# Batch-major column order within a chunk, and the third layer's per-sample products split into 32-row matmuls over four PSUM banks

A Trainium2 kernel in raw Bass, reviewed for correctness before it was run.

## The reference

~~~python
import numpy as np
import jax
import jax.numpy as jnp
def _softmax(x, axis=-1):
    return jax.nn.softmax(x, axis=axis)
def _gelu(x):
    return jax.nn.gelu(x, approximate=True)
def _silu(x):
    return jax.nn.silu(x)
def _sigmoid(x):
    return jax.nn.sigmoid(x)
def _layernorm(x, axis=-1, eps=1e-05):
    m = jnp.mean(x, axis=axis, keepdims=True)
    v = jnp.var(x, axis=axis, keepdims=True)
    return (x - m) / jnp.sqrt(v + eps)
def _scatter_add(tgt, idx, src, axis=0):
    return tgt.at[idx].add(src)
def _segment_sum(src, seg, n):
    return jax.ops.segment_sum(src, seg, n)
kernel_name = 'mk_dlrm_tower_d1_rec_r8_1a7abc'
def setup_inputs(seed: int=0):
    np.random.seed(seed)
    _w = jnp.asarray
    def _rec_inputs():
        import jax
        import jax.numpy as jnp
        _tk = jax.random.key(seed)
        dense_ctx = jax.random.normal(jax.random.fold_in(_tk, 190), (512, 16), jnp.float32)
        ids = jnp.stack([jax.random.randint(jax.random.fold_in(_tk, 200 + f), (512,), 0, v, jnp.int32) for f, v in enumerate([12500, 12500, 1250, 1250, 1000, 1000, 1250, 125000, 12500, 1250, 1250, 1000, 1250, 1250, 125000, 1000, 12500, 1250, 1250, 125000, 125000, 1250, 12500, 12500, 125000, 12500, 12500, 12500, 1250, 125000, 12500, 125000, 1000, 1000, 125000, 1250, 125000, 125000, 12500])], axis=1)
        tbl_0 = 0.05 * jax.random.normal(jax.random.fold_in(_tk, 500 + 0), (12500, 16), jnp.float32)
        tbl_1 = 0.05 * jax.random.normal(jax.random.fold_in(_tk, 500 + 1), (12500, 16), jnp.float32)
        tbl_2 = 0.05 * jax.random.normal(jax.random.fold_in(_tk, 500 + 2), (1250, 16), jnp.float32)
        tbl_3 = 0.05 * jax.random.normal(jax.random.fold_in(_tk, 500 + 3), (1250, 16), jnp.float32)
        tbl_4 = 0.05 * jax.random.normal(jax.random.fold_in(_tk, 500 + 4), (1000, 16), jnp.float32)
        tbl_5 = 0.05 * jax.random.normal(jax.random.fold_in(_tk, 500 + 5), (1000, 16), jnp.float32)
        tbl_6 = 0.05 * jax.random.normal(jax.random.fold_in(_tk, 500 + 6), (1250, 16), jnp.float32)
        tbl_7 = 0.05 * jax.random.normal(jax.random.fold_in(_tk, 500 + 7), (125000, 16), jnp.float32)
        tbl_8 = 0.05 * jax.random.normal(jax.random.fold_in(_tk, 500 + 8), (12500, 16), jnp.float32)
        tbl_9 = 0.05 * jax.random.normal(jax.random.fold_in(_tk, 500 + 9), (1250, 16), jnp.float32)
        tbl_10 = 0.05 * jax.random.normal(jax.random.fold_in(_tk, 500 + 10), (1250, 16), jnp.float32)
        tbl_11 = 0.05 * jax.random.normal(jax.random.fold_in(_tk, 500 + 11), (1000, 16), jnp.float32)
        tbl_12 = 0.05 * jax.random.normal(jax.random.fold_in(_tk, 500 + 12), (1250, 16), jnp.float32)
        tbl_13 = 0.05 * jax.random.normal(jax.random.fold_in(_tk, 500 + 13), (1250, 16), jnp.float32)
        tbl_14 = 0.05 * jax.random.normal(jax.random.fold_in(_tk, 500 + 14), (125000, 16), jnp.float32)
        tbl_15 = 0.05 * jax.random.normal(jax.random.fold_in(_tk, 500 + 15), (1000, 16), jnp.float32)
        tbl_16 = 0.05 * jax.random.normal(jax.random.fold_in(_tk, 500 + 16), (12500, 16), jnp.float32)
        tbl_17 = 0.05 * jax.random.normal(jax.random.fold_in(_tk, 500 + 17), (1250, 16), jnp.float32)
        tbl_18 = 0.05 * jax.random.normal(jax.random.fold_in(_tk, 500 + 18), (1250, 16), jnp.float32)
        tbl_19 = 0.05 * jax.random.normal(jax.random.fold_in(_tk, 500 + 19), (125000, 16), jnp.float32)
        tbl_20 = 0.05 * jax.random.normal(jax.random.fold_in(_tk, 500 + 20), (125000, 16), jnp.float32)
        tbl_21 = 0.05 * jax.random.normal(jax.random.fold_in(_tk, 500 + 21), (1250, 16), jnp.float32)
        tbl_22 = 0.05 * jax.random.normal(jax.random.fold_in(_tk, 500 + 22), (12500, 16), jnp.float32)
        tbl_23 = 0.05 * jax.random.normal(jax.random.fold_in(_tk, 500 + 23), (12500, 16), jnp.float32)
        tbl_24 = 0.05 * jax.random.normal(jax.random.fold_in(_tk, 500 + 24), (125000, 16), jnp.float32)
        tbl_25 = 0.05 * jax.random.normal(jax.random.fold_in(_tk, 500 + 25), (12500, 16), jnp.float32)
        tbl_26 = 0.05 * jax.random.normal(jax.random.fold_in(_tk, 500 + 26), (12500, 16), jnp.float32)
        tbl_27 = 0.05 * jax.random.normal(jax.random.fold_in(_tk, 500 + 27), (12500, 16), jnp.float32)
        tbl_28 = 0.05 * jax.random.normal(jax.random.fold_in(_tk, 500 + 28), (1250, 16), jnp.float32)
        tbl_29 = 0.05 * jax.random.normal(jax.random.fold_in(_tk, 500 + 29), (125000, 16), jnp.float32)
        tbl_30 = 0.05 * jax.random.normal(jax.random.fold_in(_tk, 500 + 30), (12500, 16), jnp.float32)
        tbl_31 = 0.05 * jax.random.normal(jax.random.fold_in(_tk, 500 + 31), (125000, 16), jnp.float32)
        tbl_32 = 0.05 * jax.random.normal(jax.random.fold_in(_tk, 500 + 32), (1000, 16), jnp.float32)
        tbl_33 = 0.05 * jax.random.normal(jax.random.fold_in(_tk, 500 + 33), (1000, 16), jnp.float32)
        tbl_34 = 0.05 * jax.random.normal(jax.random.fold_in(_tk, 500 + 34), (125000, 16), jnp.float32)
        tbl_35 = 0.05 * jax.random.normal(jax.random.fold_in(_tk, 500 + 35), (1250, 16), jnp.float32)
        tbl_36 = 0.05 * jax.random.normal(jax.random.fold_in(_tk, 500 + 36), (125000, 16), jnp.float32)
        tbl_37 = 0.05 * jax.random.normal(jax.random.fold_in(_tk, 500 + 37), (125000, 16), jnp.float32)
        tbl_38 = 0.05 * jax.random.normal(jax.random.fold_in(_tk, 500 + 38), (12500, 16), jnp.float32)
        _rk = jax.random.fold_in(_tk, 7)
        W_top1 = 0.05 * jax.random.normal(jax.random.fold_in(_tk, 801), (400, 512), jnp.float32)
        W_top2 = 0.0441942 * jax.random.normal(jax.random.fold_in(_tk, 802), (512, 256), jnp.float32)
        W_top3 = 0.0625 * jax.random.normal(jax.random.fold_in(_tk, 803), (256, 1), jnp.float32)
        b_top1 = jnp.zeros((512,), jnp.float32)
        b_top2 = jnp.zeros((256,), jnp.float32)
        return (dense_ctx, ids, tbl_0, tbl_1, tbl_2, tbl_3, tbl_4, tbl_5, tbl_6, tbl_7, tbl_8, tbl_9, tbl_10, tbl_11, tbl_12, tbl_13, tbl_14, tbl_15, tbl_16, tbl_17, tbl_18, tbl_19, tbl_20, tbl_21, tbl_22, tbl_23, tbl_24, tbl_25, tbl_26, tbl_27, tbl_28, tbl_29, tbl_30, tbl_31, tbl_32, tbl_33, tbl_34, tbl_35, tbl_36, tbl_37, tbl_38, W_top1, b_top1, W_top2, b_top2, W_top3)
    dense_ctx, ids, tbl_0, tbl_1, tbl_2, tbl_3, tbl_4, tbl_5, tbl_6, tbl_7, tbl_8, tbl_9, tbl_10, tbl_11, tbl_12, tbl_13, tbl_14, tbl_15, tbl_16, tbl_17, tbl_18, tbl_19, tbl_20, tbl_21, tbl_22, tbl_23, tbl_24, tbl_25, tbl_26, tbl_27, tbl_28, tbl_29, tbl_30, tbl_31, tbl_32, tbl_33, tbl_34, tbl_35, tbl_36, tbl_37, tbl_38, W_top1, b_top1, W_top2, b_top2, W_top3 = _rec_inputs()
    def _L0_rec_setup():
        import jax, jax.numpy as jnp
        import numpy as np
        B, F0, D = (512, 39, 16)
        CIN = [128, 128, 128]
        def _cin_layer(X0, Xi, W, b):
            H = W.shape[0]
            F0_, Fi = (X0.shape[1], Xi.shape[1])
            Wr = W.reshape(H, F0_, Fi)
            return jnp.einsum('hjk,bjd,bkd->bhd', Wr, X0, Xi) + b[None, :, None]
        key = jax.random.key(seed)
        ks = jax.random.split(key, 4)
        x = jax.random.normal(ks[0], (B, F0, D), dtype=jnp.float32)
        fields = [F0] + CIN
        inp = {'embedded_features': x}
        for i in range(len(CIN)):
            cin = F0 * fields[i]
            cout = fields[i + 1]
            kw = jax.random.fold_in(ks[1], i)
            inp[f'W{i}'] = jax.random.normal(kw, (cout, cin), dtype=jnp.float32) / np.sqrt(cin)
            inp[f'b{i}'] = jnp.zeros((cout,), dtype=jnp.float32)
        return inp
    _L0_rec_all = _L0_rec_setup()
    _L0_rec_in = {k: v for k, v in _L0_rec_all.items() if k in ('W0', 'b0', 'W1', 'b1', 'W2', 'b2')}
    del _L0_rec_all
    return {'dense_ctx': dense_ctx, 'ids': ids, 'tbl_0': tbl_0, 'tbl_1': tbl_1, 'tbl_2': tbl_2, 'tbl_3': tbl_3, 'tbl_4': tbl_4, 'tbl_5': tbl_5, 'tbl_6': tbl_6, 'tbl_7': tbl_7, 'tbl_8': tbl_8, 'tbl_9': tbl_9, 'tbl_10': tbl_10, 'tbl_11': tbl_11, 'tbl_12': tbl_12, 'tbl_13': tbl_13, 'tbl_14': tbl_14, 'tbl_15': tbl_15, 'tbl_16': tbl_16, 'tbl_17': tbl_17, 'tbl_18': tbl_18, 'tbl_19': tbl_19, 'tbl_20': tbl_20, 'tbl_21': tbl_21, 'tbl_22': tbl_22, 'tbl_23': tbl_23, 'tbl_24': tbl_24, 'tbl_25': tbl_25, 'tbl_26': tbl_26, 'tbl_27': tbl_27, 'tbl_28': tbl_28, 'tbl_29': tbl_29, 'tbl_30': tbl_30, 'tbl_31': tbl_31, 'tbl_32': tbl_32, 'tbl_33': tbl_33, 'tbl_34': tbl_34, 'tbl_35': tbl_35, 'tbl_36': tbl_36, 'tbl_37': tbl_37, 'tbl_38': tbl_38, 'W_top1': W_top1, 'b_top1': b_top1, 'W_top2': W_top2, 'b_top2': b_top2, 'W_top3': W_top3, 'L0_rec_W0': _L0_rec_in['W0'], 'L0_rec_b0': _L0_rec_in['b0'], 'L0_rec_W1': _L0_rec_in['W1'], 'L0_rec_b1': _L0_rec_in['b1'], 'L0_rec_W2': _L0_rec_in['W2'], 'L0_rec_b2': _L0_rec_in['b2']}
def reference(dense_ctx, ids, tbl_0, tbl_1, tbl_2, tbl_3, tbl_4, tbl_5, tbl_6, tbl_7, tbl_8, tbl_9, tbl_10, tbl_11, tbl_12, tbl_13, tbl_14, tbl_15, tbl_16, tbl_17, tbl_18, tbl_19, tbl_20, tbl_21, tbl_22, tbl_23, tbl_24, tbl_25, tbl_26, tbl_27, tbl_28, tbl_29, tbl_30, tbl_31, tbl_32, tbl_33, tbl_34, tbl_35, tbl_36, tbl_37, tbl_38, W_top1, b_top1, W_top2, b_top2, W_top3, L0_rec_W0, L0_rec_b0, L0_rec_W1, L0_rec_b1, L0_rec_W2, L0_rec_b2):
    import jax
    import jax.numpy as jnp
    def _L0_rec_ref(embedded_features, W0, b0, W1, b1, W2, b2):
        import jax, jax.numpy as jnp
        import numpy as np
        B, F0, D = (512, 39, 16)
        CIN = [128, 128, 128]
        def _cin_layer(X0, Xi, W, b):
            H = W.shape[0]
            F0_, Fi = (X0.shape[1], Xi.shape[1])
            Wr = W.reshape(H, F0_, Fi)
            return jnp.einsum('hjk,bjd,bkd->bhd', Wr, X0, Xi) + b[None, :, None]
        X0 = embedded_features
        Ws = [(W0, b0), (W1, b1), (W2, b2)]
        Xi = X0
        res = []
        for W, b in Ws:
            Xi = _cin_layer(X0, Xi, W, b)
            res.append(Xi.sum(axis=2))
        return jnp.concatenate(res, axis=1)
    e = jnp.stack([tbl_0[ids[:, 0]], tbl_1[ids[:, 1]], tbl_2[ids[:, 2]], tbl_3[ids[:, 3]], tbl_4[ids[:, 4]], tbl_5[ids[:, 5]], tbl_6[ids[:, 6]], tbl_7[ids[:, 7]], tbl_8[ids[:, 8]], tbl_9[ids[:, 9]], tbl_10[ids[:, 10]], tbl_11[ids[:, 11]], tbl_12[ids[:, 12]], tbl_13[ids[:, 13]], tbl_14[ids[:, 14]], tbl_15[ids[:, 15]], tbl_16[ids[:, 16]], tbl_17[ids[:, 17]], tbl_18[ids[:, 18]], tbl_19[ids[:, 19]], tbl_20[ids[:, 20]], tbl_21[ids[:, 21]], tbl_22[ids[:, 22]], tbl_23[ids[:, 23]], tbl_24[ids[:, 24]], tbl_25[ids[:, 25]], tbl_26[ids[:, 26]], tbl_27[ids[:, 27]], tbl_28[ids[:, 28]], tbl_29[ids[:, 29]], tbl_30[ids[:, 30]], tbl_31[ids[:, 31]], tbl_32[ids[:, 32]], tbl_33[ids[:, 33]], tbl_34[ids[:, 34]], tbl_35[ids[:, 35]], tbl_36[ids[:, 36]], tbl_37[ids[:, 37]], tbl_38[ids[:, 38]]], axis=1)
    z = _L0_rec_ref(e, L0_rec_W0, L0_rec_b0, L0_rec_W1, L0_rec_b1, L0_rec_W2, L0_rec_b2)
    z = z.reshape(z.shape[0], -1)
    h = jnp.concatenate([z, dense_ctx], axis=1)
    h = jnp.maximum(h @ W_top1 + b_top1, 0.0)
    h = jnp.maximum(h @ W_top2 + b_top2, 0.0)
    y = h @ W_top3
    return y
_drawn_inputs = setup_inputs
def setup_inputs(seed=0):
    import zlib
    import numpy as np
    out = dict(_drawn_inputs(seed))
    spreads = {'b_top1': (0.0, 0.1),
     'b_top2': (0.0, 0.1),
     'L0_rec_b0': (0.0, 0.1),
     'L0_rec_b1': (0.0, 0.1),
     'L0_rec_b2': (0.0, 0.1)}
    factors = {'tbl_0': 8.0,
     'tbl_1': 6.044,
     'tbl_2': 5.394,
     'tbl_3': 6.985,
     'tbl_4': 8.0,
     'tbl_5': 8.0,
     'tbl_6': 8.0,
     'tbl_7': 6.726,
     'tbl_8': 8.0,
     'tbl_9': 8.0,
     'tbl_10': 8.0,
     'tbl_11': 7.367,
     'tbl_12': 8.0,
     'tbl_13': 8.0,
     'tbl_14': 4.554,
     'tbl_15': 5.588,
     'tbl_16': 8.0,
     'tbl_17': 8.0,
     'tbl_18': 8.0,
     'tbl_19': 5.905,
     'tbl_20': 7.37,
     'tbl_21': 8.0,
     'tbl_22': 8.0,
     'tbl_23': 8.0,
     'tbl_24': 8.0,
     'tbl_25': 7.112,
     'tbl_26': 6.147,
     'tbl_27': 8.0,
     'tbl_28': 8.0,
     'tbl_29': 8.0,
     'tbl_30': 6.398,
     'tbl_31': 6.661,
     'tbl_32': 8.0,
     'tbl_33': 6.108,
     'tbl_34': 8.0,
     'tbl_35': 7.383,
     'tbl_36': 8.0,
     'tbl_37': 6.614,
     'tbl_38': 8.0,
     'L0_rec_W0': 3.207}
    for name, (base, spread) in spreads.items():
        noise = np.random.default_rng([zlib.crc32(name.encode()), seed]).standard_normal(out[name].shape)
        drawn = base * np.exp(spread * noise) if base else spread * noise
        out[name] = jnp.asarray(drawn.astype(out[name].dtype))
    for name, factor in factors.items():
        out[name] = (out[name] * factor).astype(out[name].dtype)
    return out
~~~

## The kernel before

This version passed the check below.

~~~python
from contextlib import ExitStack
import numpy as np
import concourse.bass as bass
from concourse import mybir
F32 = mybir.dt.float32
I32 = mybir.dt.int32
U32 = mybir.dt.uint32
ALU = mybir.AluOpType
ACT = mybir.ActivationFunctionType
AX = mybir.AxisListType
P = 128
B, F, D, H = 512, 39, 16, 128
FI, FO = 4, -(-F // 4)
FP = FI * FO
CB = P // FI
COLS = CB * D
CHUNKS = B // CB
GB = 8
GROUPS = CB // GB
R0 = F + 1
K0 = 3 * R0
T0 = (F // 2 + 1 + 2) // 3
COPIES = -(-(P + F - 1) // F)
HID1, HID2, DENSE = 512, 256, 16
XT = 4
C_FI, C_B, C_MASK = 0, FI, FI + CB
C_ID = C_MASK + GB
C_ALL = C_ID + P
def steps_with(l0_before):
    steps = []
    for s in range(F):
        if s in l0_before:
            steps.append((0, l0_before.index(s)))
        steps.append((1, s))
    return steps
STEPS_CHUNK0 = steps_with((6, 10, 14, 18, 22, 26, 30))
STEPS_NEXT = steps_with((0, 5, 10, 15, 20, 25, 30))
STEPS_LAST = [(1, s) for s in range(F)]
STEPS_FIRST = [(0, t) for t in range(T0)]
NSTEP = len(STEPS_NEXT)
RING = 10
W2_PART = F // (CHUNKS - 3)
PRODS = 4
assert len(STEPS_CHUNK0) == NSTEP == F + T0
TURN_AFTER, LAY_AFTER, X0T_AFTER, G_AFTER = 2, 12, 18, (8, 15, 21, 26)
def first_step(c):
    return T0 + NSTEP * c
def last_l0(steps):
    return steps.index((0, T0 - 1))
def slot_uses(c, i):
    slot = i % RING
    return (slot < T0) + c * len(range(slot, NSTEP, RING)) + i // RING + 1
def steps_until_free(c, i, ring):
    slot = i % ring
    if i >= ring:
        return first_step(c) + i - ring + 1
    if isinstance(c, int) and c == 0:
        return range(slot, T0, ring)[-1] + 1 if slot < T0 else 0
    return first_step(c - 1) + range(slot, NSTEP, ring)[-1] + 1
def wait_done(engine, semaphore, count):
    if not (isinstance(count, int) and count <= 0):
        engine.wait_ge(semaphore, count)
def build(nc, a):
    ctx = ExitStack()
    with ctx:
        def sb(name, shape, dt=F32):
            return ctx.enter_context(nc.sbuf_tensor(name, shape, dt))
        def ps(name, shape=(P, 512), dt=F32):
            return ctx.enter_context(nc.psum_tensor(name, list(shape), dt))
        def sem(name):
            return ctx.enter_context(nc.semaphore(name))
        const = sb("const", [P, C_ALL])
        rows = sb("rows", [P, CHUNKS, FO], I32)
        first_row = sb("first_row", [P, FO], I32)
        emb = sb("emb", [P, 2, FO * D])
        wide = sb("wide", [P, D, FP])
        x0 = sb("x0", [FP, COLS])
        x0t = sb("x0t", [P, XT, GROUPS * F])
        w0 = sb("w0", [K0, T0, H])
        w0ab = sb("w0ab", [K0, 2, T0 * H])
        w1 = sb("w1", [P, F, H])
        w2 = sb("w2", [P, F, H])
        x0a = sb("x0a", [K0, COLS])
        tiles = sb("tiles", [P, RING, COLS])
        x1 = sb("x1", [P, 2, COLS])
        x2 = sb("x2", [P, COLS])
        x2t = sb("x2t", [P, GROUPS, H])
        diag = sb("diag", [P, GROUPS, GB, F])
        prod = sb("prod", [P, PRODS, COLS])
        gram = sb("gram", [P, F, B])
        z = sb("z", [P, 3, B])
        wt1 = sb("wt1", [P, 3, HID1])
        wt1d = sb("wt1d", [DENSE, HID1])
        dense = sb("dense", [DENSE, B])
        wt2 = sb("wt2", [P, HID1 // P, HID2])
        wt3 = sb("wt3", [P, HID2 // P])
        bias = sb("bias", [P, 3])
        bias2d = sb("bias2d", [P, 1])
        bt1 = sb("bt1", [P, HID1 // P])
        bt2 = sb("bt2", [P, HID2 // P])
        y = sb("y", [1, B])
        h1, h2 = tiles[:, 0:4, :], tiles[:, 4:6, :]
        scratch = nc.dram_tensor("x0_rows", (CHUNKS, COPIES * F, COLS), F32, kind="Internal").ap()
        acc0, acc1 = ps("acc0"), ps("acc1")
        misc0, misc1 = ps("misc0"), ps("misc1")
        gps = [ps("gps0"), ps("gps1")]
        hid_ps = [ps("hid_ps0"), ps("hid_ps1")]
        ids_in, const_in, w0_in, w1_in, w2_in = (sem(n) for n in ("ids_in", "const_in", "w0_in", "w1_in", "w2_in"))
        bias_in, mlp_in, out_done = sem("bias_in"), sem("mlp_in"), sem("out_done")
        gathered = [sem(f"gathered{i}") for i in range(2)]
        tile_in = [sem(f"tile_in{i}") for i in range(RING)]
        bias2d_ready = sem("bias2d_ready")
        w0_ready = sem("w0_ready")
        rows_ready = sem("rows_ready")
        wide_ready = sem("wide_ready")
        lay_done, x0_ready = sem("lay_done"), sem("x0_ready")
        scratch_in = sem("scratch_in")
        x0a_in = sem("x0a_in")
        prod_ready = sem("prod_ready")
        main_done = sem("main_done")
        x1_ready, x2_ready = sem("x1_ready"), sem("x2_ready")
        x0t_done, x0t_ready = sem("x0t_done"), sem("x0t_ready")
        diag_ready = sem("diag_ready")
        x2t_done, x2t_ready = sem("x2t_done"), sem("x2t_ready")
        g_done, g_ready = sem("g_done"), sem("g_ready")
        z_sums = sem("z_sums")
        tail_mm, tail_act = sem("tail_mm"), sem("tail_act")
        def ring(buf, c):
            return buf[:, bass.ds(c & 1, 1), :].rearrange("p c n -> p (c n)")
        def chunk_rows(c):
            return scratch[bass.ds(c, 1), :, :].rearrange("c r n -> (c r) n")
        block = ctx.enter_context(nc.Block())
        @block.sync
        def _(sp):
            def load_x0a(c):
                for u in range(3):
                    sp.dma_start(x0a[u * R0:(u + 1) * R0, :], chunk_rows(c)[0:R0, :]).then_inc(x0a_in, 16)
            def load_tile(layer, k, c, slot):
                m, shift = (P, k) if layer else (K0, 3 * k)
                sp.dma_start(tiles[0:m, slot, :], chunk_rows(c)[shift:shift + m, :]).then_inc(tile_in[slot], 16)
            def chunk(c, steps, nxt):
                for i, (layer, k) in enumerate(steps):
                    if isinstance(c, int) and c == 0 and (layer, k) == (0, 0):
                        sp.wait_ge(scratch_in, 2 * 16)
                        load_x0a(1)
                    wait_done(sp, prod_ready, steps_until_free(c, i, RING))
                    load_tile(layer, k, c if layer else c + 1, i % RING)
                if nxt:
                    ready, free = 16 * (c + 3), first_step(c) + last_l0(steps) + 1
                    if not isinstance(c, int):
                        free = sp.to_reg(free)
                    sp.wait_ge(scratch_in, ready)
                    sp.wait_ge(prod_ready, free)
                    load_x0a(c + 2)
            sp.dma_start(rows[:, :, :], a["ids"]).then_inc(ids_in, 16)
            sp.dma_start(first_row[:, :], a["first_row"]).then_inc(ids_in, 16)
            sp.dma_start(const[:, :], a["const"]).then_inc(const_in, 16)
            sp.dma_start(w0ab[:, :, :], a["w0ab"]).then_inc(w0_in, 16)
            for i in range(3):
                sp.dma_start(bias[:, i:i + 1], a[f"b{i}"].rearrange("(p o) -> p o", o=1)).then_inc(bias_in, 16)
            sp.dma_start(w1[:, :, :], a["w1"]).then_inc(w1_in, 16)
            sp.wait_ge(scratch_in, 16)
            load_x0a(0)
            for i in range(T0):
                load_tile(0, i, 0, i)
            chunk(0, STEPS_CHUNK0, True)
            with sp.Fori(1, CHUNKS - 2) as c:
                sp.dma_start(w2[:, bass.ds((c - 1) * W2_PART, W2_PART), :],
                             a["w2"][:, bass.ds((c - 1) * W2_PART, W2_PART), :]).then_inc(w2_in, 16)
                chunk(c, STEPS_NEXT, True)
            chunk(CHUNKS - 2, STEPS_NEXT, False)
            sp.dma_start(wt1[:, :, :], a["W_top1"][0:3 * H, :].rearrange("(i p) n -> p i n", p=P)).then_inc(mlp_in, 16)
            sp.dma_start(wt1d[:, :], a["W_top1"][3 * H:, :]).then_inc(mlp_in, 16)
            sp.dma_start(dense[:, :], a["dense_t"]).then_inc(mlp_in, 16)
            sp.dma_start(wt2[:, :, :], a["W_top2"].rearrange("(i p) n -> p i n", p=P)).then_inc(mlp_in, 16)
            sp.dma_start(wt3[:, :], a["w_top3"]).then_inc(mlp_in, 16)
            sp.dma_start(bt1[:, :], a["b_top1"]).then_inc(mlp_in, 16)
            sp.dma_start(bt2[:, :], a["b_top2"]).then_inc(mlp_in, 16)
            chunk(CHUNKS - 1, STEPS_LAST, False)
            sp.wait_ge(tail_act, 8)
            sp.dma_start(a["out"].rearrange("b o -> o b"), y[:, :]).then_inc(out_done, 16)
            sp.wait_ge(out_done, 16)
        @block.gpsimd
        def _(pool):
            def gather(c, buf):
                for fo in range(FO):
                    pool.indirect_dma_start(
                        emb[:, buf, fo * D:(fo + 1) * D], None, a["tables"],
                        bass.IndirectOffsetOnAxis(ap=rows[:, c, fo:fo + 1].bitcast(U32), axis=0),
                    ).then_inc(gathered[buf], 16)
            def widen(c, buf):
                pool.wait_ge(gathered[buf], 16 * FO * (c // 2 + 1))
                if c:
                    pool.wait_ge(lay_done, c)
                e = emb[:, buf, :].rearrange("p (f d o) -> p d f o", d=D, o=1).to_broadcast([P, D, FO, FI])
                mask = const[:, C_FI:C_FI + FI].rearrange("p (d f o) -> p d f o", d=1, f=1)
                pool.tensor_tensor(wide[:, :, :].rearrange("p d (f o) -> p d f o", o=FI), e,
                                   mask.to_broadcast([P, D, FO, FI]), ALU.mult).then_inc(wide_ready, 1)
            pool.wait_ge(ids_in, 2 * 16)
            base = first_row[:, :].rearrange("p (o f) -> p o f", o=1).to_broadcast([P, CHUNKS, FO])
            pool.tensor_tensor(rows[:, :, :], rows[:, :, :], base, ALU.add).then_inc(rows_ready, 1)
            pool.wait_ge(rows_ready, 1)
            gather(0, 0)
            pool.wait_ge(const_in, 16)
            for c in range(CHUNKS):
                if c == 0:
                    widen(0, 0)
                if c + 1 < CHUNKS:
                    wait_done(pool, wide_ready, c)
                    gather(c + 1, (c + 1) % 2)
                if c:
                    widen(c, c % 2)
        @block.tensor
        def _(pe):
            def lay_out(c):
                pe.wait_ge(wide_ready, c + 1)
                for d in range(D):
                    mm = pe.matmul(misc1[0:FP, d * CB:(d + 1) * CB], wide[:, d, :], const[:, C_B:C_B + CB],
                                   start=True, stop=True)
                mm.then_inc(lay_done, 1)
            def turn_x0(c):
                pe.wait_ge(x0_ready, c + 1)
                for g in range(GROUPS):
                    mm = pe.matmul(misc1[:, g * F:(g + 1) * F], x0[0:F, g * P:(g + 1) * P],
                                   const[0:F, C_ID:C_ID + F], start=True, stop=True)
                mm.then_inc(x0t_done, 1)
            def turn_x2():
                for g in range(GROUPS):
                    mm = pe.transpose(misc0[:, g * H:(g + 1) * H], x2[:, g * P:(g + 1) * P],
                                      const[:, C_ID:C_ID + P])
                mm.then_inc(x2t_done, 1)
            def contract(layer, k, buf):
                if layer:
                    mm = pe.matmul(acc1[:, :], w1[:, k, :], prod[:, buf, :], start=(k == 0), stop=(k == F - 1))
                else:
                    mm = pe.matmul(acc0[:, :], w0[:, k, :], prod[0:K0, buf, :], start=(k == 0), stop=(k == T0 - 1))
                mm.then_inc(main_done, 1)
            def gram_group(c, g):
                if g == 0:
                    pe.wait_ge(x2t_ready, c + 1)
                    pe.wait_ge(diag_ready, c + 1)
                wait_done(pe, g_ready, GROUPS * c if g < 2 else GROUPS * c + g - 1)
                pe.matmul(gps[g % 2][:, 0:GB * F], x2t[:, g, :],
                          diag[:, g, :, :].rearrange("p b j -> p (b j)"), start=True, stop=True).then_inc(g_done, 1)
            def chunk(c, steps, prev, lay):
                for i, (layer, k) in enumerate(steps):
                    pe.wait_ge(prod_ready, first_step(c) + i + 1)
                    if layer and k == 0 and prev:
                        pe.wait_ge(x2_ready, c)
                    if not layer and k == 0:
                        pe.wait_ge(x1_ready, c + 1)
                    contract(layer, k, i % PRODS)
                    if not layer:
                        continue
                    if prev and k == TURN_AFTER:
                        pe.wait_ge(x2_ready, c)
                        wait_done(pe, x2t_ready, c - 1)
                        turn_x2()
                    if k == 1 and not prev:
                        pe.wait_ge(x0t_ready, 1)
                        lay_out(1)
                        turn_x0(1)
                    if lay and k == LAY_AFTER:
                        pe.wait_ge(x0t_ready, c + 2)
                        lay_out(c + 2)
                    if lay and k == X0T_AFTER:
                        turn_x0(c + 2)
                    if prev and k in G_AFTER:
                        gram_group(c - 1, G_AFTER.index(k))
            pe.wait_ge(const_in, 16)
            lay_out(0)
            turn_x0(0)
            pe.wait_ge(w0_ready, 1)
            for i in range(T0):
                pe.wait_ge(prod_ready, i + 1)
                contract(0, i, i % PRODS)
            pe.wait_ge(w1_in, 16)
            chunk(0, STEPS_CHUNK0, False, True)
            chunk(1, STEPS_NEXT, True, True)
            with pe.Fori(2, CHUNKS - 2) as c:
                chunk(c, STEPS_NEXT, True, True)
            chunk(CHUNKS - 2, STEPS_NEXT, True, False)
            chunk(CHUNKS - 1, STEPS_LAST, True, False)
            pe.wait_ge(x2_ready, CHUNKS)
            turn_x2()
            for g in range(GROUPS):
                gram_group(CHUNKS - 1, g)
            pe.wait_ge(w2_in, 16 * (F // W2_PART))
            pe.wait_ge(g_ready, GROUPS * CHUNKS)
            for j in range(F):
                mm = pe.matmul(acc1[:, :], w2[:, j, :], gram[:, j, :], start=(j == 0), stop=(j == F - 1))
            mm.then_inc(tail_mm, 1)
            pe.wait_ge(mlp_in, 7 * 16)
            pe.wait_ge(z_sums, 2 * CHUNKS)
            hid = [acc0, misc0, misc1, gps[0]]
            for m in range(HID1 // P):
                cols = slice(m * P, (m + 1) * P)
                pe.matmul(hid[m][:, :], wt1[:, 0, cols], z[:, 0, :], start=True, stop=False)
                pe.matmul(hid[m][:, :], wt1[:, 1, cols], z[:, 1, :], start=False, stop=False)
                pe.matmul(hid[m][:, :], wt1d[:, cols], dense[:, :], start=False, stop=False)
            pe.wait_ge(tail_act, 1)
            for m in range(HID1 // P):
                cols = slice(m * P, (m + 1) * P)
                pe.matmul(hid[m][:, :], wt1[:, 2, cols], z[:, 2, :], start=False, stop=True).then_inc(tail_mm, 1)
            hid2 = hid_ps
            for i in range(HID1 // P):
                pe.wait_ge(tail_act, 2 + i)
                for m in range(HID2 // P):
                    mm = pe.matmul(hid2[m][:, :], wt2[:, i, m * P:(m + 1) * P], h1[:, i, :],
                                   start=(i == 0), stop=(i == HID1 // P - 1))
                    if i == HID1 // P - 1:
                        mm.then_inc(tail_mm, 1)
            for i in range(HID2 // P):
                pe.wait_ge(tail_act, 6 + i)
                mm = pe.matmul(acc1[0:1, :], wt3[:, i:i + 1], h2[:, i, :],
                               start=(i == 0), stop=(i == HID2 // P - 1))
            mm.then_inc(tail_mm, 1)
        @block.vector
        def _(dve):
            def multiply(layer, c, slot, buf):
                m = P if layer else K0
                other = ring(x1, c) if layer else x0a[:, :]
                dve.tensor_tensor(prod[0:m, buf, :], tiles[0:m, slot, :], other, ALU.mult).then_inc(prod_ready, 1)
            def sum_dims(layer, c, src):
                dve.tensor_reduce(z[:, layer, bass.ds(c * CB, CB)].rearrange("p (g b) -> p g b", g=GROUPS),
                                  src.rearrange("p (g d b) -> p g b d", g=GROUPS, d=D), AX.X,
                                  ALU.add).then_inc(z_sums, 1)
            def block_diagonal(c):
                dve.wait_ge(x0t_ready, c + 1)
                wait_done(dve, g_done, GROUPS * c)
                turned = x0t[:, bass.ds(c & (XT - 1), 1), :].rearrange("p c (g o j) -> p (c g) o j", g=GROUPS, o=1)
                mask = const[:, C_MASK:C_MASK + GB].rearrange("p (g b o) -> p g b o", g=1, o=1)
                dve.tensor_tensor(diag[:, :, :, :], turned.to_broadcast([P, GROUPS, GB, F]),
                                  mask.to_broadcast([P, GROUPS, GB, F]), ALU.mult).then_inc(diag_ready, 1)
            def chunk(c, steps, prev):
                for i, (layer, k) in enumerate(steps):
                    if layer and k == 0:
                        dve.wait_ge(x1_ready, c + 1)
                    if not layer and k == 0:
                        dve.wait_ge(x0a_in, 3 * 16 * (c + 2))
                    dve.wait_ge(tile_in[i % RING], 16 * slot_uses(c, i))
                    dve.wait_ge(main_done, steps_until_free(c, i, PRODS))
                    multiply(layer, c, i % RING, i % PRODS)
                    if layer and k == 2 and prev:
                        block_diagonal(c - 1)
                    if layer and k == 3 and prev:
                        dve.wait_ge(x2_ready, c)
                        sum_dims(1, c - 1, x2[:, :])
                    if layer and k == 5:
                        sum_dims(0, c, ring(x1, c))
            dve.wait_ge(w0_in, 16)
            dve.tensor_tensor(w0[:, :, :].rearrange("p s h -> p (s h)"), w0ab[:, 0], w0ab[:, 1],
                              ALU.add).then_inc(w0_ready, 1)
            dve.wait_ge(const_in, 16)
            dve.wait_ge(x0a_in, 3 * 16)
            for i in range(T0):
                dve.wait_ge(tile_in[i], 16)
                wait_done(dve, main_done, i - PRODS + 1)
                multiply(0, -1, i, i % PRODS)
            chunk(0, STEPS_CHUNK0, False)
            chunk(1, STEPS_NEXT, True)
            with dve.Fori(2, CHUNKS - 1) as c:
                chunk(c, STEPS_NEXT, True)
            chunk(CHUNKS - 1, STEPS_LAST, True)
            block_diagonal(CHUNKS - 1)
            dve.wait_ge(x2_ready, CHUNKS)
            sum_dims(1, CHUNKS - 1, x2[:, :])
        @block.scalar
        def _(act):
            def evacuate_layout(c):
                act.wait_ge(lay_done, c + 1)
                if isinstance(c, int) and c == 0:
                    pass
                else:
                    act.wait_ge(x0t_done, c)
                    act.wait_ge(scratch_in, 16 * c)
                act.activation(x0[:, :].rearrange("p (g d b) -> p g d b", g=GROUPS, d=D),
                               misc1[0:FP, :].rearrange("p (d g b) -> p g d b", d=D, b=GB),
                               ACT.Copy).then_inc(x0_ready, 1)
                act.wait_ge(x0_ready, c + 1)
                act.dma_start(chunk_rows(c).rearrange("(u j) n -> j u n", u=COPIES),
                              x0[0:F, :].rearrange("p (u n) -> p u n", u=1).to_broadcast([F, COPIES, COLS]),
                              ).then_inc(scratch_in, 16)
            def evacuate_x0t(c):
                act.wait_ge(x0t_done, c + 1)
                act.activation(x0t[:, bass.ds(c & (XT - 1), 1), :].rearrange("p c n -> p (c n)"),
                               misc1[:, 0:GROUPS * F], ACT.Copy).then_inc(x0t_ready, 1)
            def evacuate_x1(c, steps_done):
                act.wait_ge(main_done, steps_done)
                act.activation(ring(x1, c), acc0[:, :], ACT.Identity,
                               bias=bias[:, 0:1]).then_inc(x1_ready, 1)
            def evacuate_x2(c):
                act.wait_ge(main_done, first_step(c + 1) if not isinstance(c, int) or c < CHUNKS - 1
                            else first_step(c) + len(STEPS_LAST))
                wait_done(act, x2t_done, c)
                wait_done(act, z_sums, 2 * c)
                act.activation(x2[:, :], acc1[:, :], ACT.Identity, bias=bias[:, 1:2]).then_inc(x2_ready, 1)
            def evacuate_x2t(c):
                act.wait_ge(x2t_done, c + 1)
                act.activation(x2t[:, :, :].rearrange("p g h -> p (g h)"), misc0[:, :],
                               ACT.Copy).then_inc(x2t_ready, 1)
            def evacuate_gram(c, g):
                act.wait_ge(g_done, GROUPS * c + g + 1)
                act.activation(gram[:, :, bass.ds(c * CB + g * GB, GB)],
                               gps[g % 2][:, 0:GB * F].rearrange("p (b j) -> p j b", b=GB),
                               ACT.Copy).then_inc(g_ready, 1)
            def chunk(c, prev, nxt, lay):
                if prev:
                    evacuate_x2(c - 1)
                    evacuate_x2t(c - 1)
                    evacuate_gram(c - 1, 0)
                if lay:
                    evacuate_layout(c + 2)
                if prev:
                    evacuate_gram(c - 1, 1)
                if lay:
                    evacuate_x0t(c + 2)
                if prev:
                    evacuate_gram(c - 1, 2)
                    evacuate_gram(c - 1, 3)
                if nxt:
                    evacuate_x1(c + 1, first_step(c) + last_l0(STEPS_NEXT if prev else STEPS_CHUNK0) + 1)
            act.wait_ge(bias_in, 3 * 16)
            act.mul(bias2d[:, :], bias[:, 2:3], float(D)).then_inc(bias2d_ready, 1)
            evacuate_layout(0)
            evacuate_x0t(0)
            evacuate_x1(0, T0)
            evacuate_layout(1)
            evacuate_x0t(1)
            chunk(0, False, True, True)
            chunk(1, True, True, True)
            with act.Fori(2, CHUNKS - 2) as c:
                chunk(c, True, True, True)
            chunk(CHUNKS - 2, True, True, False)
            chunk(CHUNKS - 1, True, False, False)
            evacuate_x2(CHUNKS - 1)
            evacuate_x2t(CHUNKS - 1)
            for g in range(GROUPS):
                evacuate_gram(CHUNKS - 1, g)
            act.wait_ge(tail_mm, 1)
            act.wait_ge(bias2d_ready, 1)
            act.activation(z[:, 2, :], acc1[:, :], ACT.Identity, bias=bias2d[:, 0:1]).then_inc(tail_act, 1)
            act.wait_ge(mlp_in, 7 * 16)
            for m, src in enumerate([acc0, misc0, misc1, gps[0]]):
                act.wait_ge(tail_mm, 2 + m)
                act.activation(h1[:, m, :], src[:, :], ACT.Relu, bias=bt1[:, m:m + 1]).then_inc(tail_act, 1)
            for m, src in enumerate(hid_ps):
                act.wait_ge(tail_mm, 6 + m)
                act.activation(h2[:, m, :], src[:, :], ACT.Relu, bias=bt2[:, m:m + 1]).then_inc(tail_act, 1)
            act.wait_ge(tail_mm, 8)
            act.activation(y[:, :], acc1[0:1, :], ACT.Copy).then_inc(tail_act, 1)
def constants():
    pack = np.zeros((P, C_ALL), np.float32)
    for row in range(P):
        pack[row, C_FI + row // CB] = 1.0
        pack[row, C_B + row % CB] = 1.0
        pack[row, C_MASK + row % GB] = 1.0
        pack[row, C_ID + row] = 1.0
    return pack
def layer0_layout(w):
    w = w.reshape(H, F, F)
    pair = np.zeros((K0, 2, T0, H), np.float32)
    i = np.arange(F)
    for tile in range(T0):
        for u in range(3):
            shift = 3 * tile + u
            if shift > F // 2:
                continue
            pair[R0 * u:R0 * u + F, 0, tile] = w[:, i, (i + shift) % F].T
            if shift:
                pair[R0 * u:R0 * u + F, 1, tile] = w[:, (i + shift) % F, i].T
    return pair.reshape(K0, 2, T0 * H)
def kernel(**inputs):
    import concourse.bacc as bacc
    from concourse.bass_utils import run_bass_kernel_spmd
    def host(name):
        return np.ascontiguousarray(np.asarray(inputs[name]))
    k = np.arange(P)
    w1 = host("L0_rec_W1").reshape(H, F, H)
    tables = [host(f"tbl_{f}") for f in range(F)]
    starts = np.cumsum([0] + [len(t) for t in tables])
    field = np.minimum(np.arange(FP), F - 1).reshape(FO, FI)
    arrays = {
        "tables": np.concatenate(tables),
        "ids": host("ids").reshape(CHUNKS, CB, F)[:, :, field].transpose(3, 1, 0, 2).reshape(P, CHUNKS, FO),
        "first_row": np.repeat(starts[field.T].astype(np.int32), CB, axis=0),
        "const": constants(),
        "w0ab": layer0_layout(host("L0_rec_W0")),
        "w1": np.stack([w1[:, (k + s) % F, k].T for s in range(F)], axis=1),
        "w2": host("L0_rec_W2").reshape(H, F, H).transpose(2, 1, 0),
        "b0": host("L0_rec_b0"), "b1": host("L0_rec_b1"), "b2": host("L0_rec_b2"),
        "W_top1": host("W_top1"), "W_top2": host("W_top2"),
        "dense_t": host("dense_ctx").T,
        "w_top3": host("W_top3").reshape(HID2 // P, P).T,
        "b_top1": host("b_top1").reshape(HID1 // P, P).T,
        "b_top2": host("b_top2").reshape(HID2 // P, P).T,
    }
    nc = bacc.Bacc("TRN2", target_bir_lowering=False, num_devices=1)
    aps = {}
    for name in arrays:
        arrays[name] = np.ascontiguousarray(arrays[name])
        aps[name] = nc.dram_tensor(f"in_{name}", arrays[name].shape, mybir.dt.from_np(arrays[name].dtype),
                                   kind="ExternalInput").ap()
    aps["out"] = nc.dram_tensor("out_y", (B, 1), F32, kind="ExternalOutput").ap()
    build(nc, aps)
    r = run_bass_kernel_spmd(nc, [{f"in_{n}": v for n, v in arrays.items()}], core_ids=[0])
    return r.results[0]["out_y"]
~~~

## The change

The columns of a chunk are reordered from group, dimension, sample to sample, dimension, so that each 32-partition quadrant of a transposed group holds exactly two samples. The block-diagonal operand then needs two sample blocks instead of eight. Each group's product becomes four K=32 matmuls on separate row groups of the array, and quadrant `i` always writes bank `gps[i]`. One signal per chunk announces all sixteen products, ScalarE evacuates four banks, and the second MLP layer reuses two of those banks in place of dedicated ones.

~~~diff
--- before.py
+++ after.py
@@ -14,18 +14,21 @@
 FP = FI * FO
 CB = P // FI
 COLS = CB * D
 CHUNKS = B // CB
-GB = 8
+GB = P // D
+QUAD = 32
+QB = QUAD // D
+QUADS = P // QUAD
 GROUPS = CB // GB
 R0 = F + 1
 K0 = 3 * R0
 T0 = (F // 2 + 1 + 2) // 3
 COPIES = -(-(P + F - 1) // F)
 HID1, HID2, DENSE = 512, 256, 16
 XT = 4
 C_FI, C_B, C_MASK = 0, FI, FI + CB
-C_ID = C_MASK + GB
+C_ID = C_MASK + QB
 C_ALL = C_ID + P
 def steps_with(l0_before):
     steps = []
     for s in range(F):
@@ -41,9 +44,9 @@
 RING = 10
 W2_PART = F // (CHUNKS - 3)
 PRODS = 4
 assert len(STEPS_CHUNK0) == NSTEP == F + T0
-TURN_AFTER, LAY_AFTER, X0T_AFTER, G_AFTER = 2, 12, 18, (8, 15, 21, 26)
+TURN_AFTER, LAY_AFTER, X0T_AFTER, G_AFTER = 2, 12, 18, 7
 def first_step(c):
     return T0 + NSTEP * c
 def last_l0(steps):
     return steps.index((0, T0 - 1))
@@ -84,9 +87,9 @@
         tiles = sb("tiles", [P, RING, COLS])
         x1 = sb("x1", [P, 2, COLS])
         x2 = sb("x2", [P, COLS])
         x2t = sb("x2t", [P, GROUPS, H])
-        diag = sb("diag", [P, GROUPS, GB, F])
+        diag = sb("diag", [P, GROUPS, QB, F])
         prod = sb("prod", [P, PRODS, COLS])
         gram = sb("gram", [P, F, B])
         z = sb("z", [P, 3, B])
         wt1 = sb("wt1", [P, 3, HID1])
@@ -102,10 +105,9 @@
         h1, h2 = tiles[:, 0:4, :], tiles[:, 4:6, :]
         scratch = nc.dram_tensor("x0_rows", (CHUNKS, COPIES * F, COLS), F32, kind="Internal").ap()
         acc0, acc1 = ps("acc0"), ps("acc1")
         misc0, misc1 = ps("misc0"), ps("misc1")
-        gps = [ps("gps0"), ps("gps1")]
-        hid_ps = [ps("hid_ps0"), ps("hid_ps1")]
+        gps = [ps(f"gps{i}") for i in range(QUADS)]
         ids_in, const_in, w0_in, w1_in, w2_in = (sem(n) for n in ("ids_in", "const_in", "w0_in", "w1_in", "w2_in"))
         bias_in, mlp_in, out_done = sem("bias_in"), sem("mlp_in"), sem("out_done")
         gathered = [sem(f"gathered{i}") for i in range(2)]
         tile_in = [sem(f"tile_in{i}") for i in range(RING)]
@@ -234,22 +236,26 @@
                     mm = pe.matmul(acc1[:, :], w1[:, k, :], prod[:, buf, :], start=(k == 0), stop=(k == F - 1))
                 else:
                     mm = pe.matmul(acc0[:, :], w0[:, k, :], prod[0:K0, buf, :], start=(k == 0), stop=(k == T0 - 1))
                 mm.then_inc(main_done, 1)
-            def gram_group(c, g):
-                if g == 0:
-                    pe.wait_ge(x2t_ready, c + 1)
-                    pe.wait_ge(diag_ready, c + 1)
-                wait_done(pe, g_ready, GROUPS * c if g < 2 else GROUPS * c + g - 1)
-                pe.matmul(gps[g % 2][:, 0:GB * F], x2t[:, g, :],
-                          diag[:, g, :, :].rearrange("p b j -> p (b j)"), start=True, stop=True).then_inc(g_done, 1)
+            def gram_products():
+                for g in range(GROUPS):
+                    for i in range(QUADS):
+                        at = slice(i * QUAD, (i + 1) * QUAD)
+                        mm = pe.matmul(gps[i][:, g * QB * F:(g + 1) * QB * F], x2t[at, g, :],
+                                       diag[at, g, :, :].rearrange("p b j -> p (b j)"), start=True, stop=True)
+                mm.then_inc(g_done, 1)
             def chunk(c, steps, prev, lay):
                 for i, (layer, k) in enumerate(steps):
                     pe.wait_ge(prod_ready, first_step(c) + i + 1)
                     if layer and k == 0 and prev:
                         pe.wait_ge(x2_ready, c)
                     if not layer and k == 0:
                         pe.wait_ge(x1_ready, c + 1)
+                    if layer and prev and k == G_AFTER:
+                        pe.wait_ge(x2t_ready, c)
+                        pe.wait_ge(diag_ready, c)
+                        wait_done(pe, g_ready, QUADS * (c - 1))
                     contract(layer, k, i % PRODS)
                     if not layer:
                         continue
                     if prev and k == TURN_AFTER:
@@ -264,10 +270,10 @@
                         pe.wait_ge(x0t_ready, c + 2)
                         lay_out(c + 2)
                     if lay and k == X0T_AFTER:
                         turn_x0(c + 2)
-                    if prev and k in G_AFTER:
-                        gram_group(c - 1, G_AFTER.index(k))
+                    if prev and k == G_AFTER:
+                        gram_products()
             pe.wait_ge(const_in, 16)
             lay_out(0)
             turn_x0(0)
             pe.wait_ge(w0_ready, 1)
@@ -282,12 +288,14 @@
             chunk(CHUNKS - 2, STEPS_NEXT, True, False)
             chunk(CHUNKS - 1, STEPS_LAST, True, False)
             pe.wait_ge(x2_ready, CHUNKS)
             turn_x2()
-            for g in range(GROUPS):
-                gram_group(CHUNKS - 1, g)
+            pe.wait_ge(x2t_ready, CHUNKS)
+            pe.wait_ge(diag_ready, CHUNKS)
+            pe.wait_ge(g_ready, QUADS * (CHUNKS - 1))
+            gram_products()
             pe.wait_ge(w2_in, 16 * (F // W2_PART))
-            pe.wait_ge(g_ready, GROUPS * CHUNKS)
+            pe.wait_ge(g_ready, QUADS * CHUNKS)
             for j in range(F):
                 mm = pe.matmul(acc1[:, :], w2[:, j, :], gram[:, j, :], start=(j == 0), stop=(j == F - 1))
             mm.then_inc(tail_mm, 1)
             pe.wait_ge(mlp_in, 7 * 16)
@@ -301,9 +309,9 @@
             pe.wait_ge(tail_act, 1)
             for m in range(HID1 // P):
                 cols = slice(m * P, (m + 1) * P)
                 pe.matmul(hid[m][:, :], wt1[:, 2, cols], z[:, 2, :], start=False, stop=True).then_inc(tail_mm, 1)
-            hid2 = hid_ps
+            hid2 = gps[1:3]
             for i in range(HID1 // P):
                 pe.wait_ge(tail_act, 2 + i)
                 for m in range(HID2 // P):
                     mm = pe.matmul(hid2[m][:, :], wt2[:, i, m * P:(m + 1) * P], h1[:, i, :],
@@ -322,17 +330,17 @@
                 other = ring(x1, c) if layer else x0a[:, :]
                 dve.tensor_tensor(prod[0:m, buf, :], tiles[0:m, slot, :], other, ALU.mult).then_inc(prod_ready, 1)
             def sum_dims(layer, c, src):
                 dve.tensor_reduce(z[:, layer, bass.ds(c * CB, CB)].rearrange("p (g b) -> p g b", g=GROUPS),
-                                  src.rearrange("p (g d b) -> p g b d", g=GROUPS, d=D), AX.X,
+                                  src.rearrange("p (g b d) -> p g b d", g=GROUPS, d=D), AX.X,
                                   ALU.add).then_inc(z_sums, 1)
             def block_diagonal(c):
                 dve.wait_ge(x0t_ready, c + 1)
-                wait_done(dve, g_done, GROUPS * c)
+                wait_done(dve, g_done, c)
                 turned = x0t[:, bass.ds(c & (XT - 1), 1), :].rearrange("p c (g o j) -> p (c g) o j", g=GROUPS, o=1)
-                mask = const[:, C_MASK:C_MASK + GB].rearrange("p (g b o) -> p g b o", g=1, o=1)
-                dve.tensor_tensor(diag[:, :, :, :], turned.to_broadcast([P, GROUPS, GB, F]),
-                                  mask.to_broadcast([P, GROUPS, GB, F]), ALU.mult).then_inc(diag_ready, 1)
+                mask = const[:, C_MASK:C_MASK + QB].rearrange("p (g b o) -> p g b o", g=1, o=1)
+                dve.tensor_tensor(diag[:, :, :, :], turned.to_broadcast([P, GROUPS, QB, F]),
+                                  mask.to_broadcast([P, GROUPS, QB, F]), ALU.mult).then_inc(diag_ready, 1)
             def chunk(c, steps, prev):
                 for i, (layer, k) in enumerate(steps):
                     if layer and k == 0:
                         dve.wait_ge(x1_ready, c + 1)
@@ -373,10 +381,10 @@
                     pass
                 else:
                     act.wait_ge(x0t_done, c)
                     act.wait_ge(scratch_in, 16 * c)
-                act.activation(x0[:, :].rearrange("p (g d b) -> p g d b", g=GROUPS, d=D),
-                               misc1[0:FP, :].rearrange("p (d g b) -> p g d b", d=D, b=GB),
+                act.activation(x0[:, :].rearrange("p (b d) -> p b d", d=D),
+                               misc1[0:FP, :].rearrange("p (d b) -> p b d", d=D),
                                ACT.Copy).then_inc(x0_ready, 1)
                 act.wait_ge(x0_ready, c + 1)
                 act.dma_start(chunk_rows(c).rearrange("(u j) n -> j u n", u=COPIES),
                               x0[0:F, :].rearrange("p (u n) -> p u n", u=1).to_broadcast([F, COPIES, COLS]),
@@ -398,27 +406,23 @@
             def evacuate_x2t(c):
                 act.wait_ge(x2t_done, c + 1)
                 act.activation(x2t[:, :, :].rearrange("p g h -> p (g h)"), misc0[:, :],
                                ACT.Copy).then_inc(x2t_ready, 1)
-            def evacuate_gram(c, g):
-                act.wait_ge(g_done, GROUPS * c + g + 1)
-                act.activation(gram[:, :, bass.ds(c * CB + g * GB, GB)],
-                               gps[g % 2][:, 0:GB * F].rearrange("p (b j) -> p j b", b=GB),
-                               ACT.Copy).then_inc(g_ready, 1)
+            def evacuate_gram(c):
+                act.wait_ge(g_done, c + 1)
+                to = gram[:, :, bass.ds(c * CB, CB)].rearrange("p j (g b) -> p j g b", g=GROUPS)
+                for i in range(QUADS):
+                    act.activation(to[:, :, :, i * QB:(i + 1) * QB],
+                                   gps[i][:, 0:GB * GROUPS // QUADS * F].rearrange("p (g b j) -> p j g b", g=GROUPS, b=QB),
+                                   ACT.Copy).then_inc(g_ready, 1)
             def chunk(c, prev, nxt, lay):
                 if prev:
                     evacuate_x2(c - 1)
                     evacuate_x2t(c - 1)
-                    evacuate_gram(c - 1, 0)
+                    evacuate_gram(c - 1)
                 if lay:
                     evacuate_layout(c + 2)
-                if prev:
-                    evacuate_gram(c - 1, 1)
-                if lay:
                     evacuate_x0t(c + 2)
-                if prev:
-                    evacuate_gram(c - 1, 2)
-                    evacuate_gram(c - 1, 3)
                 if nxt:
                     evacuate_x1(c + 1, first_step(c) + last_l0(STEPS_NEXT if prev else STEPS_CHUNK0) + 1)
             act.wait_ge(bias_in, 3 * 16)
             act.mul(bias2d[:, :], bias[:, 2:3], float(D)).then_inc(bias2d_ready, 1)
@@ -434,18 +438,17 @@
             chunk(CHUNKS - 2, True, True, False)
             chunk(CHUNKS - 1, True, False, False)
             evacuate_x2(CHUNKS - 1)
             evacuate_x2t(CHUNKS - 1)
-            for g in range(GROUPS):
-                evacuate_gram(CHUNKS - 1, g)
+            evacuate_gram(CHUNKS - 1)
             act.wait_ge(tail_mm, 1)
             act.wait_ge(bias2d_ready, 1)
             act.activation(z[:, 2, :], acc1[:, :], ACT.Identity, bias=bias2d[:, 0:1]).then_inc(tail_act, 1)
             act.wait_ge(mlp_in, 7 * 16)
             for m, src in enumerate([acc0, misc0, misc1, gps[0]]):
                 act.wait_ge(tail_mm, 2 + m)
                 act.activation(h1[:, m, :], src[:, :], ACT.Relu, bias=bt1[:, m:m + 1]).then_inc(tail_act, 1)
-            for m, src in enumerate(hid_ps):
+            for m, src in enumerate(gps[1:3]):
                 act.wait_ge(tail_mm, 6 + m)
                 act.activation(h2[:, m, :], src[:, :], ACT.Relu, bias=bt2[:, m:m + 1]).then_inc(tail_act, 1)
             act.wait_ge(tail_mm, 8)
             act.activation(y[:, :], acc1[0:1, :], ACT.Copy).then_inc(tail_act, 1)
@@ -453,9 +456,9 @@
     pack = np.zeros((P, C_ALL), np.float32)
     for row in range(P):
         pack[row, C_FI + row // CB] = 1.0
         pack[row, C_B + row % CB] = 1.0
-        pack[row, C_MASK + row % GB] = 1.0
+        pack[row, C_MASK + row // D % QB] = 1.0
         pack[row, C_ID + row] = 1.0
     return pack
 def layer0_layout(w):
     w = w.reshape(H, F, F)
~~~

## The check

The check is the build for the chip, then a run in the instruction-level simulator with its race detector on. The run must end, and the outputs must be finite and agree with the reference within bounds. The ways it can end:

A. it passes
B. a data race: two accesses to the same memory (SBUF, PSUM or DRAM) that nothing orders, a PSUM bank conflict among them
C. a semaphore race: a wait that different increments can meet, or an increment or clear that is not ordered with a wait and can change what the wait sees
D. deadlock or hang: instructions wait on each other for ever, whether the build finds the cycle, the simulator stops, or the run times out
E. NaN or inf turns up in an output or on the way
F. wrong values: finite, but they differ from the reference by more than the check allows
G. a read of memory that was never written or still holds another tile's data, or an access out of bounds
H. the build refuses the kernel: no space, an operand or instruction that the hardware rules do not allow, or a check of the builder such as low-precision accumulation
I. the chip stops the program with an error

## The review, before the run

**Layout.** `lay_out` still writes `misc1` column d·32+b. The new evacuation `"p (d b) -> p b d"` puts it at x0 column b·16+d. In group g, row p is therefore 16·b_in+d, and quadrant i holds b_in = 2i and 2i+1. The mask `row // D % QB` selects b_in mod 2, which matches. `sum_dims` now reads `(g b d)`, so it agrees. Tiles, `x0a`, x1 and x2 all inherit the order from `scratch`. `C_ID` moves to 38 and `C_ALL` to 166, and both are derived from the same constants on host and device.

**Product and evacuation.** `gps[i]` column g·78 + b'·39 + j holds the sum over d for sample 8g+2i+b'. The four groups fill columns 0 to 311. The read bound `GB * GROUPS // QUADS * F` is 8·4//4·39 = 312, so nothing unwritten is read. The destination `to[:, :, :, i * QB:(i + 1) * QB]` is sample 8g+2i+b' of the chunk. Both sides have three free dimensions of 39, 4 and 2.

**PSUM.** The banks are acc0, acc1, misc0, misc1 and four `gps`, which makes eight exactly. Every group uses `start=True`. That clears bits over the bank but not data (the Trainium skill, "PSUM — Partial Sum Buffer"), and nothing accumulates across groups. `lay_out` already relied on this. Different row tiles never share a bank, because row tile i writes only `gps[i]`.

**g_done.** It rises once per chunk, on the last matmul. The skill's TensorE page states that matmuls complete in program order even across row tiles, so that one increment covers all sixteen. ScalarE waits for `c + 1`. `block_diagonal(c)` waits for `c`, meaning the previous chunk's products have finished reading `diag`.

**g_ready.** It rises four times per chunk. At chunk c the PE waits for `QUADS * (c - 1)`, which is the evacuation of chunk c-2, the previous user of the banks. The last chunk's step waits for 56, the tail for 60, and the w2 matmuls for 64. All are reached.

**Reuse.**
- `x2t` is rewritten only after the earlier `evacuate_gram`, which waited on `g_done`.
- `x0t` slot (c+2)&3 last belonged to chunk c-2. ScalarE passes `g_done >= c` first, which implies `diag_ready >= c`, so that read is over.
- `misc0`, `misc1`, x0 and x2 keep their old waits.
- `hid2 = gps[1:3]` and `gps[0]` in the tail are written after `g_ready >= 64`.

**Deadlock.** The PE at k=7 needs `x2t_ready >= c`, fed by its own `turn_x2` at k=2. It also needs `diag_ready >= c`, which DVE issues after its k=2 multiply. Neither depends on the k=7 contraction. ScalarE then blocks on `g_done >= c` at k=7, before `lay_out(c + 2)` at k=12 and `turn_x0` at k=18, so its new order follows the PE's. With `PRODS = 4`, DVE never needs a PE step beyond the one being waited for. For c=1 the zero wait is skipped by `wait_done`.

**Loop values.** The waits and the `gram` offset are affine in the loop variable, as before. Slicing a rearranged dynamic view is already done in `chunk_rows(c)[0:R0, :]`.

**Numerics.** All data stay fp32. Each sum drops products that were multiplied by zero, so no accuracy is lost.

**Least trusted place.** This is `x2t[at, g, :]` with `at` starting at partition 96 and no explicit tile position. Both operands start on the same quadrant, span 32 partitions, and write from output partition 0. The TensorE page lists 0/32/64/96 as valid starts and reports four-row packing measured. A stricter builder rule for 96, or for fp32 row tiles, would be a refusal. Second is the race detector's view of one increment covering four row tiles.

Chances: A 0.75, B 0.05, C 0.01, D 0.02, E 0.01, F 0.04, G 0.01, H 0.10, I 0.01.

Forecast: A

## The result

The version passed the check.

## Why

The version passed the check, and so did the version before it with the same bounds. The second pass shows, within the check's bounds, that the column reorder, the mask and the evacuation agree. No run leaves any one of them out. The slips below are read from the code and were not run.

**Column order.** `"p (d b) -> p b d"` puts sample b, dimension d at x0 column b·16+d. A group of 128 columns then holds eight samples, and a 32-row quadrant holds two. Every reader that picks columns or rows by sample changed with it:
- the mask is `row // D % QB`;
- the reduction reads `"p (g b d) -> p g b d"`;
- the products slice partitions in steps of `QUAD`, and `evacuate_gram` puts quadrant `i` at `i * QB` within a group's samples.

The tiles, x1 and x2 only multiply or contract column by column, so any order that all operands share serves them. A mask written as row % QB would have mixed the two samples of a quadrant by the parity of d. A reduction left as `(g d b)` would have summed across samples. Either gives finite but wrong values.

**Banks.** `gps[i]` is chosen by quadrant, so each row tile of the array has a bank of its own. The four groups of one quadrant write columns 0–77, 78–155, 156–233 and 234–311. Each matmul has `start=True`, which clears the written-bits over the whole bank but leaves the data, and no later matmul adds to an earlier group's columns. Choosing the bank by `g` would have put four row tiles into one bank with nothing to keep them apart. The evacuation reads 312 columns, exactly the written ones. acc0, acc1, misc0, misc1 and four `gps` make eight banks.

**One increment for sixteen products.** `mm.then_inc(g_done, 1)` sits on the last matmul, for g=3 and i=3. ScalarE reads `gps[0]` first, after `act.wait_ge(g_done, c + 1)`, so the order rests on matmuls completing in program order. Chunk c's products make the count c+1. An increment on every product would have let that wait pass after the first product of chunk 0, and before any product of a later chunk.

**Bank reuse.** `g_ready` rises four times per chunk. Before chunk c writes the products of chunk c−1, `wait_done(pe, g_ready, QUADS * (c - 1))` demands every evacuation up to chunk c−2. For c=1 the count is 0 and the wait is skipped. The last chunk's wait is 56, the tail waits for 60, and the w2 matmuls wait for 64 = 4·16. A smaller count here need not have shown a fault: the PE also waits for `x2t_ready >= c`, and ScalarE issues `evacuate_x2t(c - 1)` after `evacuate_gram(c - 2)`. No run tries it.

**Operand reuse.** `diag` is rewritten after `wait_done(dve, g_done, c)`. `x2t` is rewritten by ScalarE after its own `evacuate_gram` of the chunk before. The `x0t` slot (c+2)&3 last held chunk c−2. ScalarE passes `g_done >= c` first, and the PE reached that only after `diag_ready >= c`, so the old read is over.

**Progress.** In code order `turn_x2` stands at k=2, the products at k=7, `lay_out(c + 2)` at k=12 and `turn_x0(c + 2)` at k=18. ScalarE now follows that order: `evacuate_x2t`, `evacuate_gram`, `evacuate_layout`, `evacuate_x0t`. Keeping products after `turn_x0(c + 2)` while moving all evacuations in front of the layout would close a cycle: `turn_x0(c + 2)` waits for `x0_ready >= c + 3`, which comes from `evacuate_layout(c + 2)`, and ScalarE would reach that only after `evacuate_gram(c - 1)` had seen those products.

**Not settled.** The pass shows no speed gain, since no timing is printed. It also does not show how close the outputs come to the bounds.

## On a chip

The simulator pass leaves open whether fp32 matmuls on four row groups really finish in issue order on a chip, which the single `g_done` increment needs. A skill page on the tensor engine reports that order from traces and measures four-row packing, but does not say the dtype was fp32; no chip run is shown. Whether the split makes the kernel faster is also open.

## The review in hindsight

The forecast was right. Three steps decided it.

- **Layout.** The review followed one column from `misc1` through x0 to row 16·b_in+d, and checked the mask, the reduction and the `gram` destination against that number.
- **Counts.** It counted `g_ready` as 56, 60 and 64 against four increments per chunk, and named which chunk's evacuation the wait at chunk c covers.
- **Row tiles.** It noticed that row tile i writes only `gps[i]`, which closes the bank question for concurrent matmuls.

The place it trusted least, `x2t[at, g, :]` starting at partition 96, raised no objection in the build. Its second doubt, one increment covering four row tiles, raised none in the race detector.

One line was thin: "`misc0`, `misc1`, x0 and x2 keep their old waits." The waits are the old ones, but ScalarE's order around them changed, so the claim needed its working. It does hold. `evacuate_layout(c + 2)` still waits for `x0t_done` and `scratch_in` of the chunks before, and the PE's `lay_out(c + 2)` still waits for `x0t_ready >= c + 2`.

## What to carry to other kernels

When a column order changes, list every reader of it (masks, reductions, transposes, evacuations) and carry one concrete index through all of them; readers that only work column by column need no change as long as all their operands share the new order. When one matmul is split over row groups of the array, give each row group its own PSUM bank. When many signals are merged into one, recount every wait on it, and check that the instruction carrying the increment completes last.
